# A change to a kernel

A Trainium2 kernel in raw Bass. Each change is traced through the code before it is run; then its result is given, and at the end why.

## The inputs

From the reference program:

~~~python
kernel_name = 'mk_xattn_ffn_d4_seqx_r8_7108c0'
~~~

The reference program's inputs, by name, type and shape:

~~~text
x: float32 [4, 512, 128]
ctx_1024: float32 [4, 77, 128]
mask_BxS2_bk0: bool [4, 77]
L0_xattn_Wq: float32 [128, 1024]
L0_xattn_Wk: float32 [128, 1024]
L0_xattn_Wv: float32 [128, 1024]
L0_xattn_Wo: float32 [1024, 128]
L0_xattn_bo: float32 [128]
L0_ffn_norm_weight: float32 [128]
L0_ffn_gate_weight: bfloat16 [8, 128]
L0_ffn_gate_bias: bfloat16 [8]
L0_ffn_mlp1_weight: bfloat16 [8, 256, 128]
L0_ffn_mlp1_bias: bfloat16 [8, 256]
L0_ffn_mlp2_weight: bfloat16 [8, 128, 128]
L0_ffn_mlp2_bias: bfloat16 [8, 128]
L1_xattn_wq_w: float32 [128, 128]
L1_xattn_wq_b: float32 [128]
L1_xattn_wk_w: float32 [128, 128]
L1_xattn_wk_b: float32 [128]
L1_xattn_wv_w: float32 [128, 128]
L1_xattn_wv_b: float32 [128]
L1_xattn_dense_w: float32 [128, 128]
L1_xattn_dense_b: float32 [128]
L1_ffn_Wr: float32 [128, 8]
L1_ffn_W1: float32 [8, 128, 512]
L1_ffn_W2: float32 [8, 512, 128]
L2_xattn_W: float32 [128, 256]
L2_xattn_b: float32 [128]
L2_ffn_W1: float32 [8, 128, 512]
L2_ffn_b1: float32 [8, 512]
L2_ffn_W2: float32 [8, 512, 128]
L2_ffn_b2: float32 [8, 128]
L3_xattn_W: float32 [128, 128]
L3_xattn_b: float32 [128]
L3_ffn_gate_w: float32 [8, 128]
L3_ffn_w1: float32 [8, 128, 128]
L3_ffn_w2: float32 [8, 128, 128]
L3_ffn_w3: float32 [8, 128, 128]
L3_ffn_w1s: float32 [1, 128, 128]
L3_ffn_w2s: float32 [1, 128, 128]
L3_ffn_w3s: float32 [1, 128, 128]
~~~

## The kernel

This version passes the check below. Parts that the changes do not touch are left out, as marked.

~~~python
import numpy as np
import concourse.bass as bass
from concourse import mybir
from contextlib import ExitStack
F32 = mybir.dt.float32
BF16 = mybir.dt.bfloat16
U8 = mybir.dt.uint8
U32 = mybir.dt.uint32
I32 = mybir.dt.int32
ALU = mybir.AluOpType
ACT = mybir.ActivationFunctionType
AXX = mybir.AxisListType.X
P = 128
B, SEQ, D = 4, 512, 128
G, J = B, SEQ // P
T = G * J
M = 77
H = 16
# ... lines 19 to 23 left out
E = 8
F = 512
FC = F // P
CAP = T * P // E
LN_EPS = 1e-5
# ... lines 29 to 37 stand in the diff
SIGNALS |= {k: [(s, G) for s in STAGES if s != "f2"] for k in ("xt", "xte")}
SIGNALS |= {k: [(s, 1) for s in STAGES] for k in ("ve", "rstd")}
SIGNALS |= {"nv": [(s, 2) for s in STAGES]}
SIGNALS |= {k: [(s, 3 * T) for s in HEADED] + [("a3", G)] for k in ("sc", "sub", "pt")}
SIGNALS |= {k: [(s, T) for s in HEADED] + [("a2", G), ("a3", G)] for k in ("out",)}
# ... lines 43 to 64 stand in the diff
class Steps:
    def __init__(self, eng, sem, base=0):
        self.eng, self.sem, self.base, self.n = eng, sem, base, 0
    def __call__(self, ins):
        self.n += 1
        ins.then_inc(self.sem, 1)
        self.eng.wait_ge(self.sem, self.base + self.n)
def build(nc, A, out):
    ctx = ExitStack()
    with ctx:
        def sb(name, shape, dt=F32):
            return ctx.enter_context(nc.sbuf_tensor(name, shape, dt))
        sems = {}
        def sem(name):
            stage, _, signal = name.partition("_")
            if stage in STAGES and signal in SIGNALS:
                name = signal
            if name not in sems:
                sems[name] = ctx.enter_context(nc.semaphore(name))
            return sems[name]
        def at(name, n):
            stage, _, signal = name.partition("_")
            base = 1 if name in FROM_ONE or (stage in STAGES and signal in FROM_ONE) else 0
            for s, count in SIGNALS.get(signal, ()) if stage in STAGES else ():
                if s == stage:
                    return sem(name), n + base
# ... lines 91 to 96 stand in the diff
        grpque = sb("grpque", [P, 2, J, P])
        grpT = grpque[:, 0, :, :]
        queT = grpque[:, 1, :, :]
        xc = grpque[:, :, :, :].rearrange("p a j n -> p (a j n)").bitcast(BF16).rearrange("p (t d) -> p t d", t=T)
        nrm = xnT[:, 0:2, :].rearrange("p a n -> p (a n)").bitcast(BF16).rearrange("p (t d) -> p t d", t=T)
        nT = xnT[:, 2:4, :].rearrange("p a n -> p (a n)").bitcast(BF16).rearrange("p (g n) -> p g n", g=G)
        ident = sb("ident", [P, P])
        identb = sb("identb", [P, P], BF16)
# ... lines 105 to 119 left out
        w13_l3 = R2[:, 0:9 * 256].rearrange("p (e n) -> p e n", e=9)
        w2_l3 = R2[:, 9 * 256:9 * 384].rearrange("p (e n) -> p e n", e=9)
# ... lines 122 to 130 left out
        prbf = prb[:, :, :].rearrange("p a n -> p (a n)")
        kvT1 = prbf[:, 0:2 * B * M].rearrange("p (a n) -> p a n", a=2)
        vblk = prbf[:, 640:640 + 2 * HM].rearrange("p (a n) -> p a n", a=2)
# ... lines 134 to 140 stand in the diff
        res1 = R2[:, 5504:5504 + T * D].rearrange("p (k n) -> p k n", k=T)
        srt2 = R3[:, 0:NBLK * D].rearrange("p (k n) -> p k n", k=NBLK)
        res2 = R3[:, NBLK * D:2 * NBLK * D].rearrange("p (k n) -> p k n", k=NBLK)
        srtT = prbf[:, 0:NBLK * P]
        hid1 = prbf[:, 2048:2048 + 2 * FC * 256].rearrange("p (a c n) -> p a c n", a=2, c=FC)
        hid2 = prbf[:, NBLK * P:NBLK * P + 2 * FC * P].rearrange("p (a c n) -> p a c n", a=2, c=FC)
        back = prbf[:, 0:T * D].rearrange("p (t n) -> p t n", t=T)
        mlpl = prT[:, 1, 0:2 * SEQ].rearrange("p (a n) -> p a n", a=2)
# ... lines 149 to 156 left out
        m1T = sb("m1T", [P, E * 2, P], BF16)
        m2r = prT[:, 0, 0:512].bitcast(BF16).rearrange("p (e n) -> p e n", e=E)
        m2T = sb("m2T", [P, E, P])
        wsel1 = m1T[:, :, :].rearrange("p a n -> p (a n)").bitcast(F32).rearrange("p (a n) -> p a n", a=2)
        wsel2 = m2T[:, :, :].rearrange("p (a c) n -> p a c n", a=2)
        b2pair = R2[:, 7552:7552 + E * D].rearrange("p (e n) -> p e n", e=E)
        m1br = sb("m1br", [E, 2 * P], BF16)
        m1bT = sb("m1bT", [P, 2, E])
        b1r = sb("b1r", [E * FC, P])
        b1T = sb("b1T", [P, E * FC])
        nwB = sb("nwB", [P, D])
# ... lines 168 to 176 left out
        onesb = sb("onesb", [P, P], BF16)
# ... lines 178 to 182 left out
        mean = sb("mean", [P, T])
        ve = sb("ve", [P, T])
        rstd = sb("rstd", [P, T])
        mx = sb("mx", [P, 2, H])
# ... lines 187 to 194 stand in the diff
        tA = sb("tA", [P, T, E])
        gs = sb("gs", [P, 12, T])
        gi = sb("gi", [P, T], I32)
        oh = sb("oh", [P, 2, T, E])
# ... lines 199 to 207 left out
        tab = sb("tab", [P, 2, NBLK])
        tabi = sb("tabi", [P, NBLK, 2], I32)
# ... lines 210 to 216 stand in the diff
        outs1 = nc.dram_tensor("outs1", [T * P, D], F32, kind="Internal").ap()
        rows2 = nc.dram_tensor("rows2", [NBLK * P, D], F32, kind="Internal").ap()
        outs2 = nc.dram_tensor("outs2", [NBLK * P, D], F32, kind="Internal").ap()
        vwd = nc.dram_tensor("vwd", [B, HM, D], F32, kind="Internal").ap()
        bank = [ctx.enter_context(nc.psum_tensor(f"bank{i}", [P, 512], F32)) for i in range(8)]
        def b4(i):
            return bank[i][:, :].rearrange("p (j n) -> p j n", j=4)
        def bb(i):
            return bank[i][:, :].bitcast(BF16).rearrange("p (j n) -> p j n", j=8)
# ... lines 226 to 239 left out
        def _(sp):
# ... lines 241 to 253 left out
            sp.dma_start(w3r[:, 0:2, :], A["L2_xattn_W"].rearrange("p (a n) -> p a n", a=2)).then_inc(sem("ld_w3"), 16)
            sp.dma_start(w3r[:, 2, :], A["L3_xattn_W"]).then_inc(sem("ld_w3"), 16)
            sp.dma_start(gw3r[:, :], A["L3_ffn_gate_w"]).then_inc(sem("ld_small"), 16)
# ... lines 257 to 264 stand in the diff
            sp.dma_start(gbB[:, :], A["L0_ffn_gate_bias"].rearrange("(a n) -> a n", a=1).partition_broadcast(P)
                         ).then_inc(sem("ld_later"), 16)
            sp.dma_start(maskw[:, :], A["mask_BxS2_bk0"].rearrange("(a n) -> a n", a=1).partition_broadcast(P)
                         ).then_inc(sem("ld_later"), 16)
# ... lines 269 to 306 left out
            def sorted_rows(name, n_it, rows, srt, res, outs, per):
                sp.wait_ge(*at(name + "_put", 16 * T))
# ... lines 309 to 323 stand in the diff
        @block.gpsimd
        def _(pool):
# ... lines 326 to 340 left out
            c(pool.affine_select(out=lower[:, :], in_=onesb[:, :], compare_op=ALU.is_gt, fill=0.0,
                                 base=0, pattern=[[1, P]], channel_multiplier=-1))
# ... lines 343 to 347 left out
            c(pool.tensor_copy(tok[:, :], i32[:, 0:T]))
# ... lines 349 to 356 stand in the diff
                pool.wait_ge(*at(name + "_ve", 1))
                pool.tensor_tensor(rstd[:, :], ve[:, :], nhalf[:, :], ALU.pow).then_inc(sem(name + "_rstd"), 1)
            def attention(name, bias):
                def scale(g, j):
# ... lines 361 to 386 left out
# ... lines 387 to 394 stand in the diff
            def dispatch(name, rows, outs):
                pool.wait_ge(*at(name + "_idx", 1))
                pool.wait_ge(*at("zeroed", 16 * NZERO))
                for t in range(T):
                    pool.indirect_dma_start(out=rows, out_offset=bass.IndirectOffsetOnAxis(ap=idx[:, 0, t:t + 1], axis=0),
                                            in_=xn[:, t, :], in_offset=None).then_inc(sem(name + "_put"), 16)
            def collect(name, n, outs):
                pool.wait_ge(*at(name + "_yst", 16 * n))
# ... lines 403 to 409 stand in the diff
            pool.tensor_copy(b2first[:, :], b2pair[:, 0, :]).then_inc(sem("b2p"), 1)
# ... lines 411 to 427 left out
        def _(pe):
# ... lines 429 to 437 left out
            def mm(o, l, r, start=True, stop=True):
                return pe.matmul(o, l, r, start=start, stop=stop)
# ... lines 440 to 590 left out
            for g in range(G):
                pe.wait_ge(*at("f0_xte", g + 1))
                for j in range(J):
# ... lines 594 to 624 stand in the diff
# ... lines 625 to 640 left out
                def up(i, a):
                    pe.wait_ge(*at("f1_w1", 2 * i + a + 1))
                    for q in range(2):
                        if later(i):
                            pe.wait_ge(*at("f1_h", 4 * i + 2 * a + q - 3))
                        for c in range(2):
                            r = mm(bank[2 * a + q][:, c * CAP:(c + 1) * CAP],
                                   wsel1[:, a, (2 * q + c) * P:(2 * q + c + 1) * P],
                                   srtT[:, 0:T * P].rearrange("p (u n) -> p u n", n=CAP)[:, 2 * i + a, :])
                        r.then_inc(sem("f1_up"), 1)
                def down(i, a, last=False):
                    pe.wait_ge(*at("f1_w2", 2 * i + a + 1))
                    pe.wait_ge(*at("f1_h", 4 * i + 2 * a + 2))
                    if later(i):
                        pe.wait_ge(*at("f1_y", 2 * i + a - 1))
                    for r in range(2):
                        for c in range(FC):
                            x = mm(b4(4 + a)[:, r, :], hid1[:, a, c, r * P:(r + 1) * P], wsel2[:, a, c, :],
                                   c == 0, c == FC - 1)
                    x.then_inc(sem("f1_dn"), 1)
# ... lines 661 to 669 left out
            def experts2():
                def up(k, a):
                    pe.wait_ge(*at("f2_w1", 2 * k + a + 1))
                    if later(k):
                        pe.wait_ge(*at("f2_h", 2 * k + a - 1))
                    for c in range(FC):
                        r = mm(b4(a)[:, c, :], wsel1[:, a, c * P:(c + 1) * P],
                               srtT[:, :].rearrange("p (k n) -> p k n", n=P)[:, k, :])
                    r.then_inc(sem("f2_up"), 1)
# ... lines 679 to 689 stand in the diff
                down(0, 0)
# ... lines 691 to 714 left out
            rank("f2")
# ... lines 716 to 722 stand in the diff
                pe.wait_ge(*at("a3_qe", g))
                mm(bank[6][:, :], w3T[:, 2, :], xnT[:, g, :]).then_inc(sem("a3_q"), 1)
# ... lines 725 to 742 left out
            for t in range(T):
                if t % J == 0:
# ... lines 745 to 790 stand in the diff
# ... lines 791 to 858 left out
            def group_buffer(name, g, used, n):
                act.wait_ge(*at(used, n))
                act.activation(grpT[:, :, :].rearrange("p j n -> p (j n)"), xnT[:, g, :], ACT.Copy
                               ).then_inc(sem(name + "_gt"), 1)
# ... lines 863 to 903 left out
            for g in range(G):
                act.wait_ge(*at("f0_xt", g + 1))
                act.activation(nT[:, g, :], bb(6 + g % 2)[:, 0:4, :].rearrange("p j n -> p (j n)"), ACT.Copy
# ... lines 907 to 919 stand in the diff
                act.activation(lg[:, :, :], lg[:, :, :], ACT.Exp).then_inc(sem(name + "_gexp"), 1)
# ... lines 921 to 959 left out
            with act.Fori(0, G) as g:
                act.wait_ge(*at("a3_q", g + 1))
                act.wait_ge(*at("a3_sc", g))
                act.activation(queT[:, :, :].rearrange("p j n -> p (j n)"), bank[6][:, :], ACT.Relu,
                               bias=cols[:, 3:4]).then_inc(sem("a3_qe"), 1)
# ... lines 965 to 968 left out
# ... lines 969 to 999 stand in the diff
                return ap.unsqueeze(ax).to_broadcast(shape)
            def one(ap, t):
                return ap.unsqueeze(2)[:, t, :]
            def copy_at(o, i):
                return dve.tensor_scalar(o, i, 1.0, None, ALU.mult)
# ... lines 1005 to 1028 left out
                              ).then_inc(sem("rowc"), 1)
# ... lines 1030 to 1036 stand in the diff
                    i.then_inc(sem(name + "_st"), 1)
# ... lines 1038 to 1052 left out
                elif name == "f2":
# ... lines 1054 to 1063 stand in the diff
                def soft(g, j, first):
# ... lines 1065 to 1111 left out
            dve.wait_ge(*at("ld_x", 16))
# ... lines 1113 to 1119 stand in the diff
                c(dve.tensor_tensor(tA[:, :, :], tA[:, :, :], bc3(iota[:, :], [P, T, E], 1), ALU.mult))
# ... lines 1121 to 1130 left out
            for t in range(T):
                i = dve.tensor_tensor_reduce(nrm[:, t, :], xc[:, t, :], xc[:, t, :], 1.0, 0.0,
                                             ALU.mult, ALU.add, gs[:, 4, t:t + 1])
# ... lines 1134 to 1143 stand in the diff
            c(dve.tensor_tensor(lgb[:, :, :], bank[5][:, 0:T * E].rearrange("p (t e) -> p t e", t=T),
                                bc3(gbB[:, :], [P, T, E], 1), ALU.add))
            dve.tensor_copy(lg[:, :, :], lgb[:, :, :]).then_inc(sem("f0_lge"), 1)
# ... lines 1147 to 1153 left out
            for a in range(2):
# ... lines 1155 to 1195 stand in the diff
                dve.tensor_copy(lg[:, :, :], bank[5][:, 0:T * E].rearrange("p (t e) -> p t e", t=T)
# ... lines 1197 to 1216 left out
                c(dve.tensor_copy(tA[:, :, :], bank[4][:, 0:T * E].rearrange("p (t e) -> p t e", t=T)))
# ... lines 1218 to 1231 stand in the diff
            top(c, lg[:, :, :], oh[:, 0, :, :], 2)
# ... lines 1233 to 1257 left out
            with dve.Fori(1, E // 2) as i:
                weights1(i, 0)
                result1(i - 1, 0)
                weights1(i, 1)
# ... lines 1262 to 1269 stand in the diff
                dve.tensor_tensor(grp(X[:, :, :], g), b4(g), grp(X[:, :, :], g), ALU.add).then_inc(sem("a2_x"), 1)
            norm("f2", lambda g: dve.wait_ge(*at("a2_x", g + 1)))
# ... lines 1272 to 1308 left out
            dve.tensor_copy(tabi[:, :, 1], tab[:, 1, :]).then_inc(sem("tabi"), 1)
            dve.wait_ge(*at("tabi", 1))
# ... lines 1311 to 1337 stand in the diff
                p3 = prb[:, 0, 0:J * M].rearrange("p (j m) -> p j m", j=J)
                c = Steps(dve, sem("a3_c"), 3 * g)
# ... lines 1340 to 1348 left out
                for j in range(J):
                    dve.scalar_tensor_tensor(X[:, J * g + j, :], b4(2)[:, j, :], gs[:, 2, j:j + 1],
                                             X[:, J * g + j, :], ALU.mult, ALU.add).then_inc(sem("a3_x"), 1)
            norm("f3", lambda g: dve.wait_ge(*at("a3_x", T)))
            c = Steps(dve, sem("f3_ch"))
# ... lines 1354 to 1381 stand in the diff
# ... lines 1382 to 1399 left out
~~~

## The check

Each version is built for the chip and then run in the instruction-level simulator with its race detector on. The run must end, and the outputs must be finite and agree with the reference within bounds. A version can fail by a data race, a semaphore race, a deadlock, NaN or inf, wrong values, a read of memory that it has not written, or a refusal by the build. The simulator fills memory that was never written with NaN and refuses most reads of bytes that still belong to an earlier tile.

## Change 1, to the kernel above

~~~diff
--- before.py
+++ after.py
@@ -29,9 +29,10 @@
 LIMIT, ALPHA = 7.0, 1.702
 MASKED = -1e30
 NZERO = T // 4 + 6
-NCONST = 20
+NCONST = 24
 NBLK = (T * P + E * (P - 1)) // P
-NU = 5 * J
+NU = G + E * G
+C3 = 3 * E
 STAGES = ["a0", "f0", "a1", "f1", "a2", "f2", "a3", "f3"]
 HEADED = ["a0", "a1"]
 SIGNALS = {k: [(s, G) for s in STAGES] for k in ("st", "ln")}
@@ -43,22 +44,23 @@
 SIGNALS |= {k: [(s, T) for s in HEADED] for k in ("sm", "rs", "p")}
 SIGNALS |= {"mx": [(s, 3 * T) for s in HEADED], "exp": [("a0", T), ("a1", T), ("a3", G)],
             "pte": [("a0", 4 * T), ("a1", 4 * T), ("a3", G)], "xb": [("a0", G), ("a1", G), ("a2", G)],
-            "x": [("a0", T), ("f0", G), ("a1", T), ("a2", G), ("a3", T), ("f3", T)],
+            "x": [("a0", T), ("f0", G), ("a1", T), ("a2", G), ("a3", T), ("f3", 2 * G)],
             "q": [("a1", G), ("a3", G)], "qe": [("a1", G), ("a3", G)],
             "lg": [("f0", 1), ("f1", 1), ("f3", 1)], "lge": [("f0", 1), ("f1", 1), ("f3", 1)],
             "gap": [("f0", 1), ("f1", 1), ("a3", G), ("f3", 1)], "gexp": [("f0", 1), ("f1", 1), ("f3", 1)],
-            "acc": [("f0", E * G)],
-            "dn": [("f0", E * G), ("f1", E), ("f2", 2 * NBLK), ("f3", NU * G)],
-            "up": [("f0", E * G), ("f1", 2 * E), ("f2", 2 * NBLK), ("f3", NU * G)],
+            "cs": [("f0", 1), ("f3", 1)], "ct": [("f0", 2), ("f3", 2)], "cte": [("f0", 2), ("f3", 2)],
+            "dn": [("f0", E * G), ("f1", E), ("f2", 2 * NBLK), ("f3", NU)],
+            "up": [("f0", E * G), ("f1", 2 * E), ("f2", 2 * NBLK), ("f3", NU)],
             "h": [("f1", 2 * E), ("f2", 2 * NBLK)]}
 SIGNALS |= {k: [("f1", E), ("f2", 2 * NBLK)] for k in ("w1", "w2")}
-SIGNALS |= {k: [("f1", E), ("f2", NBLK)] for k in ("y",)}
+SIGNALS |= {"y": [("f1", E), ("f2", 2 * NBLK)]}
 SIGNALS |= {k: [("f1", 16 * E), ("f2", 16 * NBLK)] for k in ("yst",)}
-SIGNALS |= {k: [("f1", 16 * T), ("f2", 16 * T)] for k in ("put", "got")}
+SIGNALS |= {k: [("f1", 16 * T), ("f2", 16 * T)] for k in ("put",)}
+SIGNALS |= {f"got{g}": [("f1", 16 * J), ("f2", 16 * J)] for g in range(G)}
 SIGNALS |= {"idx": [("f1", 1), ("f2", 1)], "rk": [("f1", 1), ("f2", 1)], "pre": [("f1", 1), ("f2", 1)],
             "bt": [("f1", 4), ("f2", 6)], "bte": [("f1", 4), ("f2", 6)], "xs": [("f1", 16), ("f2", 16)],
             "add": [("f1", G), ("f2", G)]}
-FROM_ONE = ["acc", "dn", "h", "f0_act", "f0_gb", "f0_lb", "f0_sg", "f0_gl", "f3_prod", "f3_hte", "f3_ht"]
+FROM_ONE = ["h"]
 HORD = [0, 2, 4, 6, 1, 3, 5, 7, 8, 10, 12, 14, 9, 11, 13, 15]
 def later(n):
     return not isinstance(n, int) or n > 0
@@ -91,6 +93,9 @@
                 base += count
             assert stage not in STAGES or signal not in SIGNALS, name
             return sem(name), n + base
+        def wait_for(eng, name, n):
+            if not isinstance(n, int) or n > 0:
+                eng.wait_ge(*at(name, n))
         X = sb("X", [P, T, D])
         xn = sb("xn", [P, T, D])
         xnT = sb("xnT", [P, G, SEQ])
@@ -134,7 +139,8 @@
         w3r = prbf[:, 3712:4096].rearrange("p (a n) -> p a n", a=3)
         zero = R1[:, B * HM:B * HM + F]
         csB = prbf[:, 3200:3200 + B * P].rearrange("p (b n) -> p b n", b=B)
-        acc = prbf[:, 0:T * D].rearrange("p (t n) -> p t n", t=T)
+        CT = prbf[0:C3, 0:T * P // 2].bitcast(BF16)
+        Csp = prbf[:, 1024:1024 + T * C3 // 2].bitcast(BF16).rearrange("p (t c) -> p t c", t=T)
         hid = prbf[:, 2048:2048 + 4 * SEQ].rearrange("p (a n) -> p a n", a=4)
         mlpg = prT[:, 0, 0:2 * SEQ].rearrange("p (a n) -> p a n", a=2)
         srt1 = R2[:, 3456:3456 + T * D].rearrange("p (k n) -> p k n", k=T)
@@ -187,8 +193,8 @@
         sm = sb("sm", [P, 2, H])
         rs = sb("rs", [P, 2, H])
         csum = sb("csum", [P, B])
-        C9 = sb("C9", [P, T, E + 1])
         C = sb("C", [P, T, E])
+        Cr = sb("Cr", [P, T, E])
         lg = sb("lg", [P, T, E])
         lg2 = sb("lg2", [P, T, E])
         lgb = sb("lgb", [P, T, E], BF16)
@@ -210,7 +216,8 @@
         idx = sb("idx", [P, 2, T], I32)
         tok = sb("tok", [P, T])
         accb = sb("accb", [P, J, D], BF16)
-        m2row = sb("m2row", [1, E, D], BF16)
+        m2row = sb("m2row", [C3, D], BF16)
+        sel = sb("sel", [C3, E, P], BF16)
         b2first = sb("b2first", [P, D])
         i32 = sb("i32", [P, 32], I32)
         rows1 = nc.dram_tensor("rows1", [2 * T * P, D], F32, kind="Internal").ap()
@@ -257,8 +264,8 @@
             sp.dma_start(b1r[:, :], A["L2_ffn_b1"].rearrange("e (c p) -> (e c) p", p=P)).then_inc(sem("ld_small"), 16)
             sp.dma_start(gw0r[:, :], A["L0_ffn_gate_weight"]).then_inc(sem("ld_small"), 16)
             sp.dma_start(m1br[:, :], A["L0_ffn_mlp1_bias"]).then_inc(sem("ld_small"), 16)
-            sp.dma_start(m2row[:, :, :], A["L0_ffn_mlp2_bias"].rearrange("(a e) d -> a e d", a=1)
-                         ).then_inc(sem("ld_later"), 16)
+            for a in range(3):
+                sp.dma_start(m2row[a * E:(a + 1) * E, :], A["L0_ffn_mlp2_bias"]).then_inc(sem("ld_later"), 16)
             sp.dma_start(wr1[:, :], A["L1_ffn_Wr"]).then_inc(sem("ld_later"), 16)
             sp.dma_start(nwB[:, :], A["L0_ffn_norm_weight"].rearrange("(a n) -> a n", a=1).partition_broadcast(P)
                          ).then_inc(sem("ld_later"), 16)
@@ -309,15 +316,16 @@
                 n = n_it * per
                 sp.dma_start(srt[:, :, :], rows[0:n * P, :].rearrange("(k p) d -> p k d", p=P)
                              ).then_inc(sem(name + "_xs"), 16)
+                y = 1 if name == "f1" else 2
                 with sp.Fori(0, n_it) as k:
-                    sp.wait_ge(*at(name + "_y", k + 1))
+                    sp.wait_ge(*at(name + "_y", y * k + y))
                     sp.dma_start(outs.rearrange("(k r p) d -> p k r d", p=P, r=per)[:, k, :, :],
                                  res.rearrange("p (k r) d -> p k r d", r=per)[:, k, :, :]
                                  ).then_inc(sem(name + "_yst"), 16)
             sorted_rows("f1", E, rows1, srt1, res1, outs1, 2)
             sorted_rows("f2", NBLK, rows2, srt2, res2, outs2, 1)
             with sp.Fori(0, G) as g:
-                sp.wait_ge(*at("f3_x", J * (g + 1)))
+                sp.wait_ge(*at("f3_x", G + g + 1))
                 sp.dma_start(out.rearrange("b (j p) d -> p b j d", p=P)[:, g, :, :], X[:, :, :].rearrange(
                     "p (b j) d -> p b j d", b=B)[:, g, :, :]).then_inc(sem("stored"), 16)
             sp.wait_ge(*at("stored", 16 * G))
@@ -349,8 +357,12 @@
             c(pool.memset(lowE[:, :, :], 1.0))
             c(pool.affine_select(out=lowE[:, :, :], in_=lowE[:, :, :], compare_op=ALU.is_gt, fill=0.0,
                                  base=0, pattern=[[1, E], [-1, E]], channel_multiplier=0))
+            c(pool.memset(sel[:, :, :], 0.0))
+            for a in range(3):
+                c(pool.affine_select(out=sel[:, :, :], in_=sel[:, :, :], compare_op=ALU.not_equal, fill=1.0,
+                                     base=-E * a, pattern=[[-1, E], [0, P]], channel_multiplier=1))
             c(pool.memset(pre[:, :, :, :], 0.0))
-            pool.wait_ge(*at("ld_later", 80))
+            pool.wait_ge(*at("ld_later", 112))
             c(pool.tensor_copy(maskf[:, :, :].rearrange("p b m -> p (b m)"), maskw[:, :].bitcast(U8)))
             assert c.n == NCONST
             def pow_rstd(name):
@@ -387,8 +399,8 @@
             with pool.Fori(0, G) as g:
                 for e in range(E):
                     n = E * g + e
-                    pool.wait_ge(*at("f0_gl", n + 1))
                     pool.wait_ge(*at("f0_sg", n + 1))
+                    pool.wait_ge(*at("f0_wl", n + 1))
                     pool.tensor_tensor(hid[:, e % 2, :], hid[:, e % 2, :], hid[:, 2 + e % 2, :],
                                        ALU.mult).then_inc(sem("f0_act"), 1)
             attention("a1", 1)
@@ -403,7 +415,7 @@
                 for t in range(T):
                     pool.indirect_dma_start(out=back[:, t, :], out_offset=None, in_=outs,
                                             in_offset=bass.IndirectOffsetOnAxis(ap=idx[:, 1, t:t + 1], axis=0)
-                                            ).then_inc(sem(name + "_got"), 16)
+                                            ).then_inc(sem(f"{name}_got{t // J}"), 16)
             pow_rstd("f1")
             dispatch("f1", rows1, outs1)
             pool.wait_ge(*at("ld_b2", 16))
@@ -594,31 +606,48 @@
                     i = mm(bank[5][:, (J * g + j) * E:(J * g + j + 1) * E], nT[:, g, j * P:(j + 1) * P], gw0T[:, :])
             i.then_inc(sem("f0_lg"), 1)
             pe.wait_ge(*at("f0_lge", 1))
+            def weight_rows(name):
+                pe.wait_ge(*at(name + "_cs", 1))
+                for a in range(2):
+                    for t in range(8):
+                        i = pe.transpose(bb(4 + a)[0:C3, t, :], Csp[:, 8 * a + t, :], identb[:, :])
+                    i.then_inc(sem(name + "_ct"), 1)
+                pe.wait_ge(*at(name + "_cte", 2))
+            def spread(k, g, e):
+                return mm(bank[k][:, :], sel[:, e, :], CT.rearrange("p (g n) -> p g n", g=G)[:, g, :])
+            weight_rows("f0")
+            def f0_up(g, e):
+                n = E * g + e
+                wait_for(pe, "f0_gv", n - 1)
+                mm(bank[e % 2][:, :], m1T[:, 2 * e, :], nT[:, g, :])
+                wait_for(pe, "f0_lv", n - 1)
+                wait_for(pe, "f0_wl", n - 1)
+                mm(bank[2 + e % 2][:, :], m1T[:, 2 * e + 1, :], nT[:, g, :])
+                spread(4 + e % 2, g, e).then_inc(sem("f0_up"), 1)
             def f0_down(g, e):
-                n = E * g + e
-                pe.wait_ge(*at("f0_act", n + 1))
-                if e >= 2:
-                    pe.wait_ge(*at("f0_acc", n - 1))
-                else:
-                    pe.wait_ge(*at("f0_acc", E * g))
+                if e == 0:
+                    wait_for(pe, "f0_ob", g)
+                pe.wait_ge(*at("f0_act", E * g + e + 1))
                 for j in range(J):
-                    mm(b4(4 + e % 2)[:, j, :], onesb[0:1, :], m2row[0:1, e, :], True, False)
-                    i = mm(b4(4 + e % 2)[:, j, :], hid[:, e % 2, j * P:(j + 1) * P], m2T[:, e, :], False, True)
+                    i = mm(b4(6)[:, j, :], hid[:, e % 2, j * P:(j + 1) * P], m2T[:, e, :], e == 0 and j == 0,
+                           e == E - 1 and j == J - 1)
                 i.then_inc(sem("f0_dn"), 1)
-            with pe.Fori(0, G) as g:
+                if e == 0:
+                    for j in range(J):
+                        mm(b4(6)[:, j, :], CT.rearrange("p (t n) -> p t n", t=T)[:, J * g + j, :], m2row[:, :],
+                           False, False)
+            def f0_group(g, first):
                 for e in range(E):
-                    n = E * g + e
+                    f0_up(g, e)
                     if e >= 2:
-                        pe.wait_ge(*at("f0_gb", n - 1))
-                        pe.wait_ge(*at("f0_lb", n - 1))
-                    else:
-                        pe.wait_ge(*at("f0_gb", E * g))
-                        pe.wait_ge(*at("f0_lb", E * g))
-                    mm(bank[e % 2][:, :], m1T[:, 2 * e, :], nT[:, g, :])
-                    mm(bank[2 + e % 2][:, :], m1T[:, 2 * e + 1, :], nT[:, g, :]).then_inc(sem("f0_up"), 1)
-                    if e:
-                        f0_down(g, e - 1)
-                f0_down(g, E - 1)
+                        f0_down(g, e - 2)
+                    elif not first:
+                        f0_down(g - 1, E - 2 + e)
+            f0_group(0, True)
+            with pe.Fori(1, G) as g:
+                f0_group(g, False)
+            f0_down(G - 1, E - 2)
+            f0_down(G - 1, E - 1)
             pe.wait_ge(*at("f0_x", G))
             attention("a1", keys1, vals1, True)
             pe.wait_ge(*at("a1_x", T))
@@ -679,11 +708,10 @@
                 def down(k, a):
                     pe.wait_ge(*at("f2_w2", 2 * k + a + 1))
                     pe.wait_ge(*at("f2_h", 2 * k + a + 1))
-                    if a == 0 and later(k):
-                        pe.wait_ge(*at("f2_y", k))
+                    if later(k):
+                        pe.wait_ge(*at("f2_y", 2 * k + a - 1))
                     for c in range(FC):
-                        x = mm(bank[4][:, 0:D], hid2[:, a, c, :], wsel2[:, a, c, :], a == 0 and c == 0,
-                               a == 1 and c == FC - 1)
+                        x = mm(bank[4 + a][:, 0:D], hid2[:, a, c, :], wsel2[:, a, c, :], c == 0, c == FC - 1)
                     x.then_inc(sem("f2_dn"), 1)
                 up(0, 0)
                 up(0, 1)
@@ -716,7 +744,7 @@
             turn_rows("f2", srt2, NBLK)
             pe.wait_ge(*at("f2_bte", 6))
             experts2()
-            pe.wait_ge(*at("f2_y", NBLK))
+            pe.wait_ge(*at("f2_y", 2 * NBLK))
             turn("a3")
             pe.wait_ge(*at("a3_xte", G))
             with pe.Fori(0, G) as g:
@@ -745,46 +773,52 @@
                     pe.wait_ge(*at("f3_xte", t // J + 1))
                 i = mm(bank[5][:, t * E:(t + 1) * E], xnT[:, t // J, (t % J) * P:(t % J + 1) * P], gw3T[:, :])
             i.then_inc(sem("f3_lg"), 1)
-            pe.wait_ge(*at("f3_lge", 1))
             pe.wait_ge(*at("ld_w_l3", 16 * 6))
-            with pe.Fori(0, G) as g:
-                pe.wait_ge(*at("f3_gt", g + 1))
-                def up(u):
-                    j, pr = u // 5, u % 5
-                    ne = 2 if pr < 4 else 1
-                    n = NU * g + u
-                    pe.wait_ge(*at("f3_prod", n - 1 if u >= 2 else NU * g))
-                    for a in range(ne):
-                        i = pe.matmul(bank[u % 2][:, a * 256:(a + 1) * 256], grpT[:, j, :],
-                                      w13_l3[:, 2 * pr + a, :], start=True, stop=True)
-                    i.then_inc(sem("f3_up"), 1)
-                def back(u):
-                    j, pr = u // 5, u % 5
-                    ne = 2 if pr < 4 else 1
-                    n = NU * g + u
-                    pe.wait_ge(*at("f3_prod", n + 1))
-                    pe.wait_ge(*at("f3_hte", n - 1 if u >= 2 else NU * g))
-                    for a in range(ne):
-                        i = pe.transpose(b4(2 + u % 2)[:, a, :], hid[:, u % 2, a * P:(a + 1) * P], ident[:, :])
-                    i.then_inc(sem("f3_ht"), 1)
-                def down(u):
-                    j, pr = u // 5, u % 5
-                    ne = 2 if pr < 4 else 1
-                    n = NU * g + u
-                    pe.wait_ge(*at("f3_hte", n + 1))
-                    if pr == 0:
-                        pe.wait_ge(*at("f3_x", J * g + j - 1 if j >= 2 else J * g))
-                    for a in range(ne):
-                        i = mm(bank[4 + j % 2][:, 0:D], hid[:, 2 + u % 2, a * P:(a + 1) * P],
-                               w2_l3[:, 2 * pr + a, :], pr == 0 and a == 0, pr == 4)
-                    i.then_inc(sem("f3_dn"), 1)
-                for u in range(NU + 2):
-                    if u < NU:
-                        up(u)
-                    if 1 <= u <= NU:
-                        back(u - 1)
-                    if u >= 2:
-                        down(u - 2)
+            def f3_up(n, s, e, g):
+                if e < E:
+                    pe.wait_ge(*at("f3_sx", n - G + 1))
+                    src = mlpl[:, s, :]
+                else:
+                    src = xnT[:, g, :]
+                wait_for(pe, "f3_silu", n - 1)
+                mm(bank[s][:, :], w13_l3[:, e, 0:P], src)
+                wait_for(pe, "f3_hd", n - 1)
+                mm(bank[2 + s][:, :], w13_l3[:, e, P:2 * P], src).then_inc(sem("f3_up"), 1)
+            def f3_down(n, s, e, g):
+                pe.wait_ge(*at("f3_hd", n + 1))
+                if e in (0, E):
+                    wait_for(pe, "f3_x", g + (G if e == 0 else 0))
+                for j in range(J):
+                    i = mm(b4(6)[:, j, :], hid[:, s, j * P:(j + 1) * P], w2_l3[:, e, :], e in (0, E) and j == 0,
+                           e >= E - 1 and j == J - 1)
+                i.then_inc(sem("f3_dn"), 1)
+            def f3_spread(n, s, e, g):
+                spread(4 + s, g, e).then_inc(sem("f3_bc"), 1)
+            for g in range(G):
+                f3_up(g, g % 2, E, g)
+                if g:
+                    f3_down(g - 1, (g - 1) % 2, E, g - 1)
+            weight_rows("f3")
+            f3_spread(G, 0, 0, 0)
+            f3_spread(G + 1, 1, 1, 0)
+            f3_down(G - 1, (G - 1) % 2, E, G - 1)
+            def f3_group(g, first, last):
+                n = G + E * g
+                for e in range(E):
+                    f3_up(n + e, e % 2, e, g)
+                    if e < E - 2:
+                        f3_spread(n + e + 2, e % 2, e + 2, g)
+                    elif not last:
+                        f3_spread(n + e + 2, e % 2, e + 2 - E, g + 1)
+                    if e:
+                        f3_down(n + e - 1, (e - 1) % 2, e - 1, g)
+                    elif not first:
+                        f3_down(n - 1, (E - 1) % 2, E - 1, g - 1)
+            f3_group(0, True, False)
+            with pe.Fori(1, G - 1) as g:
+                f3_group(g, False, False)
+            f3_group(G - 1, False, True)
+            f3_down(NU - 1, (E - 1) % 2, E - 1, G - 1)
         @block.scalar
         def _(act):
             job = [0]
@@ -907,13 +941,30 @@
                                ).then_inc(sem("f0_xte"), 1)
             act.wait_ge(*at("f0_gap", 1))
             act.activation(gs[:, 3, :], gs[:, 2, :], ACT.Exp).then_inc(sem("f0_gexp"), 1)
-            with act.Fori(0, G) as g:
+            def weight_rows(name):
+                for a in range(2):
+                    act.wait_ge(*at(name + "_ct", a + 1))
+                    act.activation(CT[:, 8 * P * a:8 * P * (a + 1)],
+                                   bb(4 + a)[0:C3, :, :].rearrange("p j n -> p (j n)"), ACT.Copy
+                                   ).then_inc(sem(name + "_cte"), 1)
+            weight_rows("f0")
+            def f0_unit(g, e):
+                n, s = E * g + e, e % 2
+                act.wait_ge(*at("f0_up", n + 1))
+                wait_for(act, "f0_sg", n - 1)
+                wait_for(act, "f0_gl", n - 1)
+                act.activation(mlpg[:, s, :], bank[s][:, :], ACT.Identity, bias=m1bT[:, 0, e:e + 1]
+                               ).then_inc(sem("f0_gv"), 1)
+                act.activation(mlpl[:, s, :], bank[2 + s][:, :], ACT.Identity, bias=m1bT[:, 1, e:e + 1]
+                               ).then_inc(sem("f0_lv"), 1)
+                act.wait_ge(*at("f0_gb", n + 1))
+                wait_for(act, "f0_act", n - 1)
+                act.activation(hid[:, 2 + s, :], mlpg[:, s, :], ACT.Sigmoid, scale=ALPHA).then_inc(sem("f0_sg"), 1)
+            for e in range(E):
+                f0_unit(0, e)
+            with act.Fori(1, G) as g:
                 for e in range(E):
-                    n = E * g + e
-                    act.wait_ge(*at("f0_gb", n + 1))
-                    act.wait_ge(*at("f0_act", n - 1 if e >= 2 else E * g))
-                    act.activation(hid[:, 2 + e % 2, :], mlpg[:, e % 2, :], ACT.Sigmoid, scale=ALPHA
-                                   ).then_inc(sem("f0_sg"), 1)
+                    f0_unit(g, e)
             attention("a1", True)
             def gates_exp(name):
                 act.wait_ge(*at(name + "_gap", 1))
@@ -969,31 +1020,18 @@
                 act.activation(prT[0:M, 0, 0:J * P], bank[1][0:M, :], ACT.Copy).then_inc(sem("a3_pte"), 1)
             turned("f3")
             gates_exp("f3")
-            act.wait_ge(*at("f3_c", 1))
-            act.wait_ge(*at("f3_xte", G))
+            def silu(n, s):
+                act.wait_ge(*at("f3_up", n + 1))
+                wait_for(act, "f3_hd", n - 1)
+                act.activation(mlpg[:, s, :], bank[s][:, :], ACT.Silu).then_inc(sem("f3_silu"), 1)
+            silu(0, 0)
+            silu(1, 1)
+            weight_rows("f3")
+            for g in range(2, G):
+                silu(g, g % 2)
             with act.Fori(0, G) as g:
-                group_buffer("f3", g, "f3_up", NU * g)
-                def silu(u):
-                    j, pr = u // 5, u % 5
-                    ne = 2 if pr < 4 else 1
-                    act.wait_ge(*at("f3_up", NU * g + u + 1))
-                    act.wait_ge(*at("f3_prod", NU * g + u - 1 if u >= 2 else NU * g))
-                    for a in range(ne):
-                        i = act.activation(mlpg[:, u % 2, a * P:(a + 1) * P], bank[u % 2][:, a * 256:a * 256 + P],
-                                           ACT.Silu, scale=C9[:, J * g + j, 2 * pr + a:2 * pr + a + 1])
-                    i.then_inc(sem("f3_silu"), 1)
-                def hte(u):
-                    j, pr = u // 5, u % 5
-                    ne = 2 if pr < 4 else 1
-                    act.wait_ge(*at("f3_ht", NU * g + u + 1))
-                    act.wait_ge(*at("f3_dn", NU * g + u - 1 if u >= 2 else NU * g))
-                    act.activation(hid[:, 2 + u % 2, 0:ne * P], bank[2 + u % 2][:, 0:ne * P], ACT.Copy
-                                   ).then_inc(sem("f3_hte"), 1)
-                for u in range(NU + 1):
-                    if u < NU:
-                        silu(u)
-                    if u:
-                        hte(u - 1)
+                for e in range(E):
+                    silu(G + E * g + e, e % 2)
         @block.vector
         def _(dve):
             def bc3(ap, shape, ax):
@@ -1030,7 +1068,7 @@
             dve.tensor_scalar(maskf[:, :, :], maskf[:, :, :], MASKED, None, ALU.mult).then_inc(sem("rowc"), 1)
             dve.wait_ge(*at("rowc", 2))
             def norm(name, wait_x):
-                with dve.Fori(0, G) as g:
+                for g in range(G):
                     wait_x(g)
                     for j in range(J):
                         i = dve.bn_stats(st[:, J * g + j, :], X[:, J * g + j, :])
@@ -1054,10 +1092,10 @@
                     dve.wait_ge(*at("a2_xt", G))
                 elif name != "a0":
                     dve.wait_ge(*at(name + "_xt", 0))
-                with dve.Fori(0, G) as g:
+                for g in range(G):
                     for j in range(J):
                         t = J * g + j
-                        i = dve.tensor_scalar(xn[:, t, :], X[:, t, :], one(mean[:, :], t), one(rstd[:, :], t),
+                        i = dve.tensor_scalar(xn[:, t, :], X[:, t, :], mean[:, t:t + 1], rstd[:, t:t + 1],
                                               ALU.subtract, ALU.mult)
                     i.then_inc(sem(name + "_ln"), 1)
             def attention(name, wait_x):
@@ -1113,7 +1151,7 @@
             attention("a0", lambda g: None)
             def grp(tile, g):
                 return tile.rearrange("p (g j) d -> p g (j d)", g=G)[:, g, :].rearrange("p (j d) -> p j d", j=J)
-            dve.wait_ge(*at("ld_later", 80))
+            dve.wait_ge(*at("ld_later", 112))
             def top(c, src, dst, m):
                 c(dve.tensor_reduce(gs[:, m, :], src, AXX, ALU.max))
                 c(dve.tensor_tensor(tA[:, :, :], src, bc3(gs[:, m, :], [P, T, E], 2), ALU.is_equal))
@@ -1134,10 +1172,10 @@
             c(i)
             dve.tensor_scalar(gs[:, 0, :], gs[:, 4, :], 1.0 / D, LN_EPS, ALU.mult, ALU.add).then_inc(sem("f0_ms"), 1)
             dve.wait_ge(*at("f0_rms", 1))
-            with dve.Fori(0, G) as g:
+            for g in range(G):
                 for j in range(J):
                     t = J * g + j
-                    i = dve.scalar_tensor_tensor(nrm[:, t, :], xc[:, t, :], one(gs[:, 1, :], t), nwB[:, :],
+                    i = dve.scalar_tensor_tensor(nrm[:, t, :], xc[:, t, :], gs[:, 1, t:t + 1], nwB[:, :],
                                                  ALU.mult, ALU.mult)
                 i.then_inc(sem("f0_nrm"), 1)
             dve.wait_ge(*at("f0_lg", 1))
@@ -1155,41 +1193,55 @@
                 i = dve.tensor_tensor(oh[:, a, :, :], oh[:, a, :, :], bc3(gs[:, 8 + a, :], [P, T, E], 2), ALU.mult)
             c(i)
             c(dve.tensor_tensor(C[:, :, :], oh[:, 0, :, :], oh[:, 1, :, :], ALU.add))
-            dve.memset(acc, 0.0).then_inc(sem("acc0"), 1)
-            dve.wait_ge(*at("acc0", 1))
-            def accumulate(name, g, e, n, dst, upto):
-                dve.wait_ge(*at(name + "_dn", upto))
-                dve.wait_ge(*at(name + "_acc", n))
-                for j in range(J):
-                    i = dve.scalar_tensor_tensor(dst[:, J * g + j, :], b4(4 + e % 2)[:, j, :], C[:, J * g + j, e:e + 1],
-                                                 dst[:, J * g + j, :], ALU.mult, ALU.add)
-                i.then_inc(sem(name + "_acc"), 1)
-            with dve.Fori(0, G) as g:
-                for e in range(E):
-                    n = E * g + e
-                    s = e % 2
-                    dve.wait_ge(*at("f0_up", n + 1))
-                    dve.wait_ge(*at("f0_sg", n - 1 if e >= 2 else E * g))
-                    dve.wait_ge(*at("f0_gl", n))
-                    dve.tensor_scalar(mlpg[:, s, :], bank[s][:, :], m1bT[:, 0, e:e + 1], LIMIT, ALU.add, ALU.min
-                                      ).then_inc(sem("f0_gb"), 1)
-                    dve.tensor_scalar(mlpl[:, s, :], bank[2 + s][:, :], m1bT[:, 1, e:e + 1], -LIMIT, ALU.add, ALU.max
-                                      ).then_inc(sem("f0_lb"), 1)
-                    dve.wait_ge(*at("f0_lb", n + 1))
-                    dve.tensor_scalar(mlpl[:, s, :], mlpl[:, s, :], LIMIT, 1.0, ALU.min, ALU.add
-                                      ).then_inc(sem("f0_l1"), 1)
-                    dve.wait_ge(*at("f0_l1", n + 1))
-                    dve.wait_ge(*at("f0_dn", n - 1 if e >= 2 else E * g))
-                    dve.tensor_tensor(hid[:, s, :], mlpl[:, s, :], mlpg[:, s, :], ALU.mult).then_inc(sem("f0_gl"), 1)
-                    if e:
-                        accumulate("f0", g, e - 1, n - 1, acc, n)
-                accumulate("f0", g, E - 1, E * g + E - 1, acc, E * g + E)
-                dve.wait_ge(*at("f0_acc", E * (g + 1)))
-                c = Steps(dve, sem("f0_fin"), 2 * g)
-                c(copy_at(accb[:, :, :], grp(acc, g)))
+            def split(name, c):
+                c(dve.tensor_copy(Csp[:, :, 0:E], C[:, :, :]))
+                c(dve.tensor_tensor(Cr[:, :, :], C[:, :, :], Csp[:, :, 0:E], ALU.subtract))
+                c(dve.tensor_copy(Csp[:, :, E:2 * E], Cr[:, :, :]))
+                c(dve.tensor_tensor(Cr[:, :, :], Cr[:, :, :], Csp[:, :, E:2 * E], ALU.subtract))
+                dve.tensor_copy(Csp[:, :, 2 * E:3 * E], Cr[:, :, :]).then_inc(sem(name + "_cs"), 1)
+            split("f0", c)
+            def f0_clamped(g, e):
+                n, s = E * g + e, e % 2
+                dve.wait_ge(*at("f0_gv", n + 1))
+                dve.tensor_scalar(mlpg[:, s, :], mlpg[:, s, :], LIMIT, None, ALU.min).then_inc(sem("f0_gb"), 1)
+                dve.wait_ge(*at("f0_lv", n + 1))
+                dve.tensor_scalar(mlpl[:, s, :], mlpl[:, s, :], -LIMIT, LIMIT, ALU.max, ALU.min
+                                  ).then_inc(sem("f0_lb"), 1)
+            def f0_product(g, e):
+                n, s = E * g + e, e % 2
+                dve.wait_ge(*at("f0_gb", n + 1))
+                dve.wait_ge(*at("f0_lb", n + 1))
+                wait_for(dve, "f0_dn", n - 1)
+                dve.scalar_tensor_tensor(hid[:, s, :], mlpl[:, s, :], 1.0, mlpg[:, s, :], ALU.add, ALU.mult
+                                         ).then_inc(sem("f0_gl"), 1)
+            def f0_weighted(g, e):
+                n, s = E * g + e, e % 2
+                dve.wait_ge(*at("f0_up", n + 1))
+                dve.wait_ge(*at("f0_gl", n + 1))
+                dve.tensor_tensor(hid[:, s, :], hid[:, s, :], bank[4 + s][:, :], ALU.mult).then_inc(sem("f0_wl"), 1)
+            def f0_sum(g):
+                dve.wait_ge(*at("f0_dn", E * (g + 1)))
+                c = Steps(dve, sem("f0_fin"), g)
+                dve.tensor_scalar(accb[:, :, :], b4(6), 1.0, None, ALU.mult).then_inc(sem("f0_ob"), 1)
+                dve.wait_ge(*at("f0_ob", g + 1))
                 c(dve.tensor_tensor(accb[:, :, :], accb[:, :, :], grp(xc[:, :, :], g), ALU.add))
                 dve.tensor_tensor(grp(X[:, :, :], g), accb[:, :, :], grp(X[:, :, :], g), ALU.add
                                   ).then_inc(sem("f0_x"), 1)
+            def f0_group(g, first):
+                for e in range(E):
+                    f0_clamped(g, e)
+                    if e:
+                        f0_weighted(g, e - 1)
+                    elif not first:
+                        f0_weighted(g - 1, E - 1)
+                    f0_product(g, e)
+                    if e == 3 and not first:
+                        f0_sum(g - 1)
+            f0_group(0, True)
+            with dve.Fori(1, G) as g:
+                f0_group(g, False)
+            f0_weighted(G - 1, E - 1)
+            f0_sum(G - 1)
             attention("a1", lambda g: dve.wait_ge(*at("f0_x", g + 1)))
             def gates(name, c):
                 dve.wait_ge(*at(name + "_lg", 1))
@@ -1218,14 +1270,13 @@
             def chosen(c, m):
                 c(dve.tensor_tensor(tA[:, :, :], tA[:, :, :], oh[:, 0, :, :], ALU.mult))
                 c(dve.tensor_reduce(gs[:, m, :], tA[:, :, :], AXX, ALU.add))
-            def summed(name, weight):
-                dve.wait_ge(*at(name + "_got", 16 * T))
-                with dve.Fori(0, G) as g:
-                    for j in range(J):
-                        t = J * g + j
-                        i = dve.scalar_tensor_tensor(X[:, t, :], back[:, t, :], weight(t), X[:, t, :],
-                                                     ALU.mult, ALU.add)
-                    i.then_inc(sem(name + "_add"), 1)
+            def summed(name, g, weight):
+                dve.wait_ge(*at(f"{name}_got{g}", 16 * J))
+                for j in range(J):
+                    t = J * g + j
+                    i = dve.scalar_tensor_tensor(X[:, t, :], back[:, t, :], weight(t), X[:, t, :], ALU.mult, ALU.add)
+                i.then_inc(sem(name + "_add"), 1)
+                dve.wait_ge(*at(name + "_add", g + 1))
             norm("f1", lambda g: dve.wait_ge(*at("a1_x", T)))
             c = Steps(dve, sem("f1_c"))
             gates("f1", c)
@@ -1262,8 +1313,7 @@
                 result1(i - 1, 1)
             result1(E // 2 - 1, 0)
             result1(E // 2 - 1, 1)
-            summed("f1", lambda t: one(gs[:, 9, :], t))
-            norm("a2", lambda g: dve.wait_ge(*at("f1_add", g + 1)))
+            norm("a2", lambda g: summed("f1", g, lambda t: gs[:, 9, t:t + 1]))
             for g in range(G):
                 dve.wait_ge(*at("a2_out", g + 1))
                 dve.wait_ge(*at("a2_xb", g + 1))
@@ -1311,27 +1361,36 @@
             dve.wait_ge(*at("ld_w1_l2", 16))
             dve.wait_ge(*at("ld_w2_l2", 16))
             dve.wait_ge(*at("b2p", E + 1))
-            def weights2(k, a):
+            def result2(k, a):
+                e = dve.value_load(tabi[0:1, k, 0:1], min_val=0, max_val=E - 1) if a == 0 else None
+                dve.wait_ge(*at("f2_dn", 2 * k + a + 1))
+                if a:
+                    dve.wait_ge(*at("f2_y", 2 * k + 1))
+                dve.tensor_tensor(res2[:, k, :], bank[4 + a][:, 0:D], b2pair[:, e, :] if a == 0 else res2[:, k, :],
+                                  ALU.add).then_inc(sem("f2_y"), 1)
+            def first2(k, a):
                 e = dve.value_load(tabi[0:1, k, a:a + 1], min_val=0, max_val=E - 1)
                 if later(k):
                     dve.wait_ge(*at("f2_up", 2 * k + a - 1))
                 copy_at(wsel1[:, a, :], w1_l2[:, e, :]).then_inc(sem("f2_w1"), 1)
+                return e
+            def second2(k, a, e):
                 if later(k):
                     dve.wait_ge(*at("f2_dn", 2 * k + a - 1))
                 copy_at(wsel2[:, a, :, :], w2_l2[:, e, :, :]).then_inc(sem("f2_w2"), 1)
-            def result2(k):
-                e = dve.value_load(tabi[0:1, k, 0:1], min_val=0, max_val=E - 1)
-                dve.wait_ge(*at("f2_dn", 2 * k + 2))
-                dve.tensor_tensor(res2[:, k, :], bank[4][:, 0:D], b2pair[:, e, :], ALU.add).then_inc(sem("f2_y"), 1)
-            weights2(0, 0)
-            weights2(0, 1)
+            def weights2(k, between):
+                e0 = first2(k, 0)
+                e1 = first2(k, 1)
+                second2(k, 0, e0)
+                between(0)
+                second2(k, 1, e1)
+                between(1)
+            weights2(0, lambda a: None)
             with dve.Fori(1, NBLK) as k:
-                weights2(k, 0)
-                result2(k - 1)
-                weights2(k, 1)
-            result2(NBLK - 1)
-            summed("f2", lambda t: 0.5)
-            norm("a3", lambda g: dve.wait_ge(*at("f2_add", g + 1)))
+                weights2(k, lambda a: result2(k - 1, a))
+            result2(NBLK - 1, 0)
+            result2(NBLK - 1, 1)
+            norm("a3", lambda g: summed("f2", g, lambda t: 0.5))
             with dve.Fori(0, G) as g:
                 dve.wait_ge(*at("a3_sc", g + 1))
                 dve.wait_ge(*at("a3_pt", g))
@@ -1354,28 +1413,46 @@
             gates("f3", c)
             top_two(c, lg[:, :, :], 2)
             c(dve.tensor_tensor(oh[:, 0, :, :], oh[:, 0, :, :], oh[:, 1, :, :], ALU.add))
-            dve.memset(C9[:, :, E:E + 1], 1.0)
-            dve.tensor_tensor(C9[:, :, 0:E], oh[:, 0, :, :], lg[:, :, :], ALU.mult).then_inc(sem("f3_c"), 1)
-            dve.wait_ge(*at("f3_c", 1))
-            with dve.Fori(0, G) as g:
-                for u in range(NU + 3):
-                    if u < NU:
-                        j, pr = u // 5, u % 5
-                        ne = 2 if pr < 4 else 1
-                        dve.wait_ge(*at("f3_silu", NU * g + u + 1))
-                        dve.wait_ge(*at("f3_ht", NU * g + u - 1 if u >= 2 else NU * g))
-                        for a in range(ne):
-                            i = dve.scalar_tensor_tensor(hid[:, u % 2, a * P:(a + 1) * P],
-                                                         bank[u % 2][:, a * 256 + P:(a + 1) * 256],
-                                                         C9[:, J * g + j, 2 * pr + a:2 * pr + a + 1],
-                                                         mlpg[:, u % 2, a * P:(a + 1) * P], ALU.mult, ALU.mult)
-                        i.then_inc(sem("f3_prod"), 1)
-                    if u >= 7 and (u - 7) % 5 == 0:
-                        j = (u - 7) // 5
-                        dve.wait_ge(*at("f3_dn", NU * g + 5 * (j + 1)))
-                        t = J * g + j
-                        dve.tensor_tensor(X[:, t, :], bank[4 + j % 2][:, 0:D], X[:, t, :], ALU.add
-                                          ).then_inc(sem("f3_x"), 1)
+            c(dve.tensor_tensor(C[:, :, :], oh[:, 0, :, :], lg[:, :, :], ALU.mult))
+            split("f3", c)
+            def f3_hidden(n, s):
+                dve.wait_ge(*at("f3_silu", n + 1))
+                wait_for(dve, "f3_dn", n - 1)
+                dve.tensor_tensor(hid[:, s, :], mlpg[:, s, :], bank[2 + s][:, :], ALU.mult
+                                  ).then_inc(sem("f3_hd"), 1)
+            def f3_sum(n, g, k):
+                dve.wait_ge(*at("f3_dn", n))
+                if k >= G or not isinstance(k, int):
+                    dve.wait_ge(*at("f3_x", G))
+                dve.tensor_tensor(grp(X[:, :, :], g), b4(6), grp(X[:, :, :], g), ALU.add
+                                  ).then_inc(sem("f3_x"), 1)
+            def f3_scaled(n, s, g):
+                dve.wait_ge(*at("f3_bc", n - G + 1))
+                wait_for(dve, "f3_up", n - 1)
+                dve.tensor_tensor(mlpl[:, s, :], xnT[:, g, :], bank[4 + s][:, :], ALU.mult
+                                  ).then_inc(sem("f3_sx"), 1)
+            for g in range(G):
+                f3_hidden(g, g % 2)
+                if g:
+                    f3_sum(g, g - 1, 0)
+            f3_scaled(G, 0, 0)
+            f3_scaled(G + 1, 1, 0)
+            f3_sum(G, G - 1, 0)
+            def f3_group(g, first, last):
+                n = G + E * g
+                for e in range(E):
+                    f3_hidden(n + e, e % 2)
+                    if e < E - 2:
+                        f3_scaled(n + e + 2, e % 2, g)
+                    elif not last:
+                        f3_scaled(n + e + 2, e % 2, g + 1)
+                    if e == 0 and not first:
+                        f3_sum(n, g - 1, G)
+            f3_group(0, True, False)
+            with dve.Fori(1, G - 1) as g:
+                f3_group(g, False, False)
+            f3_group(G - 1, False, True)
+            f3_sum(NU, G - 1, G)
 _INS = ['x', 'ctx_1024', 'mask_BxS2_bk0', 'L0_xattn_Wq', 'L0_xattn_Wk', 'L0_xattn_Wv', 'L0_xattn_Wo', 'L0_xattn_bo',
         'L0_ffn_norm_weight', 'L0_ffn_gate_weight', 'L0_ffn_gate_bias', 'L0_ffn_mlp1_weight', 'L0_ffn_mlp1_bias',
         'L0_ffn_mlp2_weight', 'L0_ffn_mlp2_bias', 'L1_xattn_wq_w', 'L1_xattn_wq_b', 'L1_xattn_wk_w', 'L1_xattn_wk_b',
~~~

### Trace

1. Hunks in order.
   - Constants: `NCONST` 20 to 24, `NU = G + E * G` = 36, `C3` = 24.
   - Signal table: `acc` dropped, `cs`/`ct`/`cte` added, `f2_y` doubled, `got` split per group, `FROM_ONE` cut to `h`; `wait_for` added.
   - Buffers: `CT` and `Csp` in `prbf` replace `acc`; `Cr`, `sel` and a 24-row `m2row` are new, `C9` goes.
   - sp: three `m2row` loads, `f2_y` and `f3_x` waits.
   - Pool: `sel` built, `ld_later` 112, f0 product waits `f0_sg` and `f0_wl`, `got{t // J}`.
   - PE: f0 rewritten over banks 0 to 6 with `f0_ob`; f2 down in banks 4 and 5; f3 rewritten.
   - ACT: bias reads of banks 0 to 3 in f0, `CT` evacuation, f3 silu.
   - DVE: static norm loops, `split`, f0 clamp/product/weighted/sum, `summed` per group, f2 reordering, f3 rewritten.

2. Constants. Pool adds one memset and three `affine_select`, so 20 + 4 = 24 agrees with the assert. For `sel`, the selector is -8a + c - e; where it is zero the fill 1.0 is written, so rows c = e, 8 + e and 16 + e carry ones. The `ld_later` count was five loads (80); `m2row` now takes three, so seven loads give 112. Both printed waits moved to 112.

3. Do `CT` and `Csp` collide? `CT` takes `prbf` fp32 columns 0 to 1023 (2048 bf16 on 24 partitions). `Csp` takes 16*24/2 = 192 columns, 1024 to 1215. `hid` starts at 2048. All three are disjoint, and the dropped `acc` held 0 to 2047 over the same stage. `Csp` is written by DVE, turned by PE after `f0_cs`, and copied by ACT after `f0_ct`; PE reads `CT` after `f0_cte` 2. Closed.

4. Do the transposes into banks 4 and 5 overwrite live logits? Bank 5 is read by DVE into `lgb`, the step after waits on it, and PE waits `f0_lge` and then `f0_cs`, both later on DVE. Eight blocks of 128 bf16 fill exactly 2 KiB per bank. Closed.

5. Bank 6 accumulation. `start` is true only at e == 0 and j == 0. The Trainium skill's PSUM page states that a first matmul clears the written bits of the whole 2 KiB bank in the quadrants it writes, so j = 1 to 3 overwrite and later matmuls add. The bias matmuls with start False add onto j = 0 to 3 already written. The arithmetic is sound, since the three bf16 parts of `C` sum against three copies of the bias.

6. f0 slot hazards. ACT rewrites `mlpg[s]` after `f0_sg` n-1 and `f0_gl` n-1, so unit n-2 has been read. The sigmoid waits `f0_gb` n+1 for the clamp and `f0_act` n-1 for `hid[2+s]`. DVE rewrites `hid[s]` after `f0_dn` n-1, meaning the down of unit n-2 is complete. PE rewrites banks after `f0_gv`, `f0_lv` and `f0_wl` n-1. No unordered access among these.

7. Progress in f0, group 0. PE order is up(0), up(1), up(2), down(0), up(3), down(1), ..., up(7), down(5). `wait_for(pe, "f0_ob", g)` with g = 0 adds no wait. DVE product(2) waits `f0_dn` 1, given by down(0), which needs `f0_act` 1, which needs weighted(0), issued by DVE during e = 1. This chain is fine through unit 7, whose product waits `f0_dn` 6, given by down(5).

8. Progress at g = 1. PE at e = 0: up(8), then `f0_down(0, 6)`. At e = 1: up(9), then `f0_down(0, 7)`, taking `f0_dn` to 8. At e = 2: up(10), then `f0_down(1, 0)`, which is unit 8 and begins with `wait_for(pe, "f0_ob", g)`, i.e. `f0_ob` >= 1. Who supplies that? The only increment is in `f0_sum`: `b4(6), 1.0, None, ALU.mult).then_inc(sem("f0_ob"), 1)`. `f0_sum(0)` is called from DVE `f0_group(1, False)` under `if e == 3 and not first`, after `f0_product(g, e)` of e = 3.

9. Can DVE reach that call? In group 1, product e = 0 has n = 8 and waits `f0_dn` 7: met. At e = 1, n = 9 waits 8: met by down(7). At e = 2, n = 10, `wait_for(dve, "f0_dn", n - 1)` waits for 9. The ninth increment belongs to down of unit 8, exactly the one PE holds behind `f0_ob` 1. DVE does not pass to e = 3, so `f0_ob` stays 0. PE waits on DVE and DVE on PE.

10. Does an offset break the loop? `dn` has left `FROM_ONE`, so its base is 0 and f0 is its first stage. `ob` is not in `SIGNALS`, so `at("f0_ob", 1)` is value 1 on its own semaphore. Suppose an initial increment of `dn` still existed in an unprinted line: product at e = 3 (n = 11) would need 10 while the count stood at 9, again before the sum. The circle survives. It does not depend on timing either, since both waits sit in program order on their queues.

11. Remaining places, briefly. In f3, `f3_down` of the first unit of a group waits `f3_x` G + g, and `f3_sum(n, g - 1, G)` runs at e = 0 of the group right after `f3_hidden(n)`, whose `f3_dn` wait is n-1, given by down of n-2 in the previous group; that one moves. f2 waits `2 * NBLK` for `y` with two increments per block, and sp waits 2k + 2. `got0` to `got3` each take 4 gathers, 64 = 16 * J. These agree.

12. Weighing. No build refusal or earlier race shows in the printed lines before f0 group 1. The stop in steps 8 and 9 is certain on every schedule: PE at `f0_ob` >= 1, DVE at `f0_dn` >= 9, then Pool and ACT starve behind them. The forecast is a hang.

Verdict before the run: it deadlocks (chance of passing: 3 in 100).

### Result

The version deadlocked.

~~~text
DeadlockException: Deadlock detected!
simulate(): machine quiescent with 7 timeline(s) still parked — deadlock:
  Core 0: PE waits for DVE, DVE waits for PE.
  The program has branches, so an instruction said to be still to come may never run.
  Core 0: PE is stuck at I-1704 (EventSemaphore, just before kernel.py:451): f0_ob (Sem169) is 0 and must be >= 1. DVE I-4905 (TensorScalarPtr, kernel.py:1225) would add 1, but comes 8 instructions after I-4890, where DVE is stuck; 1 more instruction would add to it.
  Core 0: DVE is stuck at I-4890 (TensorScalarPtr, kernel.py:1215): dn (Sem168) is 8 and must be >= 9. PE I-1681 (Matmult, kernel.py:451) adds 1 on each pass of its loop, and PE is stuck in that loop at I-1704; 45 more instructions would add to it.
  Core 0: ACT is stuck at I-3692 (EventSemaphore, just before kernel.py:956): up (Sem165) is 11 and must be >= 12. PE I-1670 (Matmult, kernel.py:451) adds 1 on each pass of its loop, and PE is stuck in that loop at I-1704; 47 more instructions would add to it.
  Core 0: PL is stuck at I-337 (TensorTensor, kernel.py:404): f0_wl (Sem142) is 10 and must be >= 11. DVE I-4858 (TensorTensor, kernel.py:1221) adds 1 on each pass of its loop, and DVE is stuck in that loop at I-4890; 8 more instructions would add to it.
  Core 0: SP is stuck at I-121 (DMACopy, kernel.py:304): out (Sem121) is 16 and must be >= 32. PE I-1888 (Matmult, kernel.py:451) would add 1, but comes 117 instructions after I-1704, where PE is stuck; 12 more instructions would add to it.
~~~

## Trying a fix

Steps 8 and 9 found it: PE at `f0_ob` >= 1 and DVE at `dn` >= 9 await each other; the sum must precede the third product. The same slip stands in f3: ACT awaits `f3_ct` before `silu(2)`, while PE's down of unit 2 needs `f3_hd` 3 before `weight_rows`.

~~~diff
--- before.py
+++ after.py
@@ -1025,9 +1025,7 @@
                 wait_for(act, "f3_hd", n - 1)
                 act.activation(mlpg[:, s, :], bank[s][:, :], ACT.Silu).then_inc(sem("f3_silu"), 1)
-            silu(0, 0)
-            silu(1, 1)
+            for g in range(G):
+                silu(g, g % 2)
             weight_rows("f3")
-            for g in range(2, G):
-                silu(g, g % 2)
             with act.Fori(0, G) as g:
                 for e in range(E):
@@ -1236,5 +1234,5 @@
                         f0_weighted(g - 1, E - 1)
                     f0_product(g, e)
-                    if e == 3 and not first:
+                    if e == 1 and not first:
                         f0_sum(g - 1)
             f0_group(0, True)
~~~

At e == 1 the product and the sum both need `f0_dn` 8, which PE gives before it asks for `f0_ob`. The third product then finds its ninth count. In f3 the four silus need only four ups and `f3_hd` 2, so down of unit 2 can run and `f3_ct` follows. No count changes. The remaining risk is a race or a buffer overlap in left-out lines, later than the first hang. Chance of passing: 72 in 100.

The patched version passed the check.

The run confirms that both orders move and that no race or wrong value remained behind them; the patched version was not run on a chip. The ACT hunk was not tested alone. The patch cures both circles. In f0 the sum asks for no more than product e = 1 already did. In f3 ACT now copies `CT` after all four silus, giving up the copy's place between them. PE's warm-up order was the other place to mend.

## Why change 1 failed

Two program-ordered waits, each fed only from behind the other, stop on every schedule. A chip would hang as well; the Trainium skill's hang page lists unsatisfiable semaphore waits as a cause.

Before the change, f0 alternated banks 4 and 5, and DVE ran `accumulate` for a unit straight after the next unit's product, or, for a group's last unit, at the group's end, before that product. The bank was therefore released before any wait that needed its next use. One accumulator in bank 6 moved that release to `f0_sum`, once per group, and `if e == 3` put it behind a product that needs the next group's first down.

The second fault follows the same rule through three engines: PE's down needs DVE's product, DVE needs ACT's silu, and ACT stood at a copy that PE feeds only after its warm-up loop. Before the change, f3 had no copy of `CT`, and ACT's `silu` and `hte` followed PE's `up` and `back` unit by unit.

The trace in hindsight. The forecast was right, and steps 8 and 9 decided it; the `dn` count of 8 against a target of 9 in the message settles step 10's doubt: there is no offset and no initial increment.

Step 11 is false in "right after `f3_hidden(n)`": at e = 0 `f3_scaled` stands between, with its own `f3_bc` and `f3_up` waits. PE gives both counts before the down that the sum awaits, so its conclusion that this place moves still holds.

Step 11 also skipped the f3 warm-up, which holds a second deadlock by the printed lines. No run showed it, since f0 stops first and the patched version mends both places at once. A list of ACT's calls, `silu(0, 0)`, `silu(1, 1)`, `weight_rows("f3")`, beside PE's loop would have shown it before the run.

To carry over. When a software-pipelined loop is rewritten with a shared accumulator bank, write both engines' wait lists for the first trip after the peeled group and check that the release of the bank is issued before the first wait on its engine that can be met only after that release, here the wait for the next group's first down. Waits for those of the next group's ups that PE issues ahead of that down may stand before it, since those neither need the bank nor stand behind PE's wait for it. Do the same for each warm-up loop, including the engine that copies in between.
